# A change to a kernel

A Trainium2 kernel in raw Bass. Each change is traced through the code before it is run; then its result is given, and at the end why.

## The inputs

From the reference program:

~~~python
kernel_name = 'mk_macaron_d1_jaxref_r4_6a38c8'
~~~

The reference program's inputs, by name, type and shape:

~~~text
L0_attn_resid: float32 [2, 1024, 1024]
L0_attn_Wq: float32 [1024, 1024]
L0_attn_Wk: float32 [1024, 256]
L0_attn_Wv: float32 [1024, 256]
L0_attn_Wo: float32 [1024, 1024]
L0_ffn_gate_w: float32 [8, 1024]
L0_ffn_base_w: float32 [1024, 1024]
L0_ffn_base_b: float32 [1024]
L0_ffn_lora_A: float32 [8, 16, 1024]
L0_ffn_lora_B: float32 [8, 1024, 16]
~~~

## The kernel

This version passes the check below. Parts that the changes do not touch are left out, as marked.

~~~python
from contextlib import ExitStack
import numpy as np
import concourse.bass as bass
from concourse import mybir
F32 = mybir.dt.float32
F32R = mybir.dt.float32r
BF16 = mybir.dt.bfloat16
U32 = mybir.dt.uint32
ALU = mybir.AluOpType
ACT = mybir.ActivationFunctionType
P = 128
B, T, D = 2, 1024, 1024
N = B * T
KC = D // P
NT = N // P
HALF = 512
NH, NKV, DH = 32, 8, 32
G = NH // NKV
NG = B * NKV
E, R = 8, 16
ER = E * R
WIDE = D + ER + E
# ... lines 23 to 29 left out
def wait_apart(eng, sem, value, passed):
    eng.wait_ge(sem, value)
    eng.sem_inc(passed, 1)
def ffn_weights(nc, ctx, name):
    def pair(n, shape):
        return [ctx.enter_context(nc.sbuf_tensor(f"{name}_{n}_{part}", shape, F32R)) for part in ("hi", "lo")]
    return {"wt": pair("wt", [P, KC, WIDE]),
# ... lines 37 to 43 stand in the diff
    with ExitStack() as ctx:
        def sb(n, shape, dt):
            return ctx.enter_context(nc.sbuf_tensor(f"{name}_{n}", shape, dt))
        def sem(n):
            return ctx.enter_context(nc.semaphore(f"{name}_{n}"))
# ... lines 49 to 55 stand in the diff
            wo_hi, wo_lo = attn["wo"]
            ctxT = [sb("ctxT", [P, 2, KC, P], F32R), attn["first_ctx"]]
        x_ring = sb("x_ring", [P, 4, D], F32)
        half_bias = sb("half_bias", [P, D], F32)
        h = sb("h", [P, D], F32)
# ... lines 61 to 63 left out
        mv = sb("mv", [P, 2], F32)
        std = sb("std", [P, 1], F32)
        rstd = sb("rstd", [P, 1], F32)
        eps = sb("eps", [P, 1], F32)
# ... lines 68 to 77 left out
        wf2 = sb("wf2", [P, E], F32)
        w_full = sb("w_full", [P, E, 1], F32)
# ... lines 80 to 86 stand in the diff
        PARTS = [slice(0, 400), slice(400, 800), slice(800, D)]
        def part_ps(part, par):
            return ps[:, 2 + part + (par if part == 2 else 0), 0:PARTS[part].stop - PARTS[part].start]
        def gl_ps(par, a, z):
            at = D - PARTS[2].start
            return ps[:, 4 + par, at + a:at + z]
        first_ps = ps[:, 2:4, :]
        wo_ps = ps[:, 6:8, :]
        lowT_ps = ps[:, 0, 0:P]
        last_lora_ps = ps[:, 1, 0:D - PARTS[2].start]
        pair_ps = [[ps[:, 2, 0:400], ps[:, 3, 0:400], ps[:, 4, 0:WIDE - 800]],
                   [ps[:, 6, 0:400], ps[:, 7, 0:400], ps[:, 5, 0:WIDE - 800]]]
        def added_ps(part, t, par):
            if prep and isinstance(t, int) and t == 1:
                return pair_ps[1][part] if part < 2 else ps[:, 2, 0:D - PARTS[2].start]
            return part_ps(part, par) if part < 2 else last_lora_ps
# ... lines 103 to 125 stand in the diff
        w_hi_done = sem("w_hi_done")
        w_lo_done = sem("w_lo_done")
        ln_step = sem("ln_step")
        std_ready = sem("std_ready")
        h_ready = sem("h_ready")
        h_turned = sem("h_turned")
# ... lines 132 to 145 left out
        stored = [sem(f"stored{s}") for s in range(4)]
        def x_wait(eng, i, u):
            eng.wait_ge(x_loaded[u % 4], (i + u // 4) * 16 + 16)
        def first_tile(t):
            return isinstance(t, int) and t == 0
        def load_x(eng, t, s):
            eng.dma_start(x_ring[:, s, :], x_src[bass.ds(t * P, P), :]).then_inc(x_loaded[s], 16)
        def load_bias(eng):
            eng.dma_start(half_bias[:], base_b.rearrange("(a n) -> a n", a=1).broadcast_to([P, D])).then_inc(bias_loaded, 16)
        def load_ctx(eng, t, par):
            for part, src in enumerate((attn["ctx_hi"], attn["ctx_lo"])):
                eng.dma_start(ctxT[par][:, part, :, :].bitcast(F32), src[bass.ds(t, 1), :, :, :].rearrange("t c p n -> p (t c) n")).then_inc(ctx_loaded[par], 16)
        def run_tiles(eng, step):
            for u in range(2 if prep else 0, 4):
                step(0, u, u, 3)
            with eng.Fori(1, NT // 4 - 1, 1) as i:
                for u in range(4):
# ... lines 163 to 168 stand in the diff
        @block.sync
        def _(sp):
            if prep:
# ... lines 172 to 178 stand in the diff
            if prep:
                for c in range(KC + 1):
                    if c == 1:
                        load_x(sp, 1, 1)
                    if c in RAW_FREE:
                        sp.wait_ge(w_lo_done, RAW_FREE[c])
# ... lines 185 to 193 stand in the diff
            if attn:
# ... lines 195 to 202 stand in the diff
            def step(i, t, u, more):
                if attn and more >= 2 and not first_tile(t):
                    sp.wait_ge(wo_done, 2 * t + 2)
                    load_ctx(sp, t + 2, u % 2)
                if more >= 3:
# ... lines 208 to 213 stand in the diff
                    half = slice((u % 2) * P // 2, (u % 2 + 1) * P // 2)
                    sp.dma_start(prep["copy"]["wt"][bass.ds(2 * i + u // 2, 1), half, :].rearrange("c p n -> (c p) n"),
                                 prep["ffn_w"][bass.ds(2 * i + u // 2, 1), half, :].rearrange("c p n -> (c p) n")).then_inc(copy_stored, 16)
                sp.wait_ge(ffn_added, 3 * t + 6)
                sp.dma_start(x_dst[bass.ds(t * P, P), :], x_ring[:, u, :]).then_inc(stored[u], 16)
            if prep:
# ... lines 220 to 222 left out
            for s in range(4):
                sp.wait_ge(stored[s], 16 * (NT // 4) + (16 if s == 3 else 0))
            if prep:
                sp.wait_ge(copy_stored, 16 * (1 + NT))
# ... lines 227 to 242 left out
        def _(pe):
# ... lines 244 to 258 left out
            def turn_h(t):
                pe.wait_ge(h_ready, t + 1)
                pe.wait_ge(hT_lo_done, t)
                if not isinstance(t, int) or t > 0:
                    pe.wait_ge(lowT_lo_done, t)
                    pe.wait_ge(ffn_added, 3 * t)
                for c in range(KC):
                    last = pe.transpose(hT_ps[:, c, :], h[:, c * P:(c + 1) * P], ident[:])
                last.then_inc(h_turned, 1)
            def base(t, par, part, landing=False):
# ... lines 269 to 276 left out
                for c in range(KC):
                    if landing:
                        pe.wait_ge(w_lo_done, c + 1)
                    last = split_products(pe, out, hT_hi[:, par, c, :], hT_lo[:, par, c, :],
# ... lines 281 to 283 left out
            def pair_chunk(t, c, parts):
                pe.wait_ge(hT_lo_done, t + 1)
                pe.wait_ge(w_lo_done, c + 1)
                for part in parts:
                    cols = slice(PARTS[part].start, WIDE if part == 2 else PARTS[part].stop)
                    last = split_products(pe, pair_ps[t][part], hT_hi[:, t, c, :], hT_lo[:, t, c, :],
# ... lines 290 to 303 left out
            def project(t, u, banks, added):
                par = u % 2
                pe.wait_ge(ctx_loaded[par], 32 * (t // 2) + 32)
                for half in range(2):
                    if added is not None:
                        pe.wait_ge(wo_added, added + half)
                    cols = slice(half * HALF, (half + 1) * HALF)
                    for c in range(KC):
                        last = split_products(pe, banks[:, half, :], ctxT[par][:, 0, c, :], ctxT[par][:, 1, c, :],
                                              wo_hi[:, c, cols], wo_lo[:, c, cols], c == 0, c == KC - 1)
# ... lines 314 to 320 stand in the diff
                turn_h(0)
            if prep:
# ... lines 323 to 325 left out
                turn_h(1)
# ... lines 327 to 356 left out
            def step(i, t, u, more):
# ... lines 358 to 361 left out
                if attn and more >= 2 and not first_tile(t):
# ... lines 363 to 367 left out
            run_tiles(pe, step)
# ... lines 369 to 375 stand in the diff
                    act.activation(bt_hi[:], raw_view(c)[:, 0:D], ACT.Copy, scale=2.0).then_inc(w_hi_done, 1)
# ... lines 377 to 385 left out
            def high_hT(t, par):
                act.wait_ge(h_turned, t + 1)
                act.activation(hT_hi[:, par, :, :], hT_ps, ACT.Copy).then_inc(hT_hi_done, 1)
            def deviation(t):
                act.wait_ge(ln_step, 4 * t + 3)
# ... lines 391 to 397 stand in the diff
                    act.activation(bt_hi[:], bt_lo[:].bitcast(F32), ACT.Copy, scale=2.0).then_inc(w_hi_done, 1)
            if prep:
                act.activation(spare[:], eps[:], ACT.Sqrt)
            deviation(0)
            if prep:
# ... lines 403 to 430 left out
            def step(i, t, u, more):
# ... lines 432 to 434 left out
                    high_hT(t + 1, (u + 1) % 2)
# ... lines 436 to 441 stand in the diff
        @block.vector
        def _(dve):
            def low_weight(c):
                dve.wait_ge(w_hi_done, c + 1)
                if c < KC:
                    dve.scalar_tensor_tensor(wt_lo[:, c, :], raw_view(c), 0.5, wt_hi[:, c, :].bitcast(F32),
                                             ALU.mult, ALU.subtract).then_inc(w_lo_done, 1)
                else:
                    dve.scalar_tensor_tensor(bt_lo[:], raw_view(c)[:, 0:D], 2.0, bt_hi[:].bitcast(F32),
                                             ALU.mult, ALU.subtract).then_inc(w_lo_done, 1)
            def moments(i, t, u):
                x = x_ring[:, u % 4, :]
                if attn is None:
                    x_wait(dve, i, u)
                else:
                    dve.wait_ge(wo_added, 2 * t + 4)
                for half in range(2):
                    dve.bn_stats(stats[:, half, :], x[:, half * HALF:(half + 1) * HALF]).then_inc(ln_step, 1)
                wait_apart(dve, ln_step, 4 * t + 2, passed)
                dve.bn_aggr(mv[:], stats[:, :, :].rearrange("p a b -> p (a b)")).then_inc(ln_step, 1)
            def normalize(t, u):
                dve.wait_ge(std_ready, t + 1)
                dve.reciprocal(rstd[:], std[:]).then_inc(ln_step, 1)
                dve.wait_ge(ln_step, 4 * t + 4)
                dve.wait_ge(h_turned, t)
                dve.tensor_scalar(h[:], x_ring[:, u % 4, :], mv[:, 0:1], rstd[:, 0:1], ALU.subtract, ALU.mult).then_inc(h_ready, 1)
            def low_hT(t, par):
                dve.wait_ge(hT_hi_done, t + 1)
                dve.tensor_tensor(hT_lo[:, par, :, :], hT_ps, hT_hi[:, par, :, :].bitcast(F32),
                                  ALU.subtract).then_inc(hT_lo_done, 1)
            def routing(t, par):
# ... lines 473 to 485 left out
                dve.tensor_tensor(w2[:], expgap[:], w1[:], ALU.mult).then_inc(route, 1)
                dve.tensor_scalar(wf1[:], expert[:], idx_f[:, 0:1], w1[:, 0:1], ALU.is_equal, ALU.mult).then_inc(route, 1)
                dve.wait_ge(route, ROUTE * t + 8)
                dve.tensor_scalar(wf2[:], expert[:], idx_f[:, 1:2], w2[:, 0:1], ALU.is_equal, ALU.mult).then_inc(route, 1)
# ... lines 490 to 493 left out
                dve.tensor_tensor(low_s[:].rearrange("p (e r) -> p e r", r=R),
                                  gl_ps(par, 0, ER).rearrange("p (e r) -> p e r", r=R),
                                  w_full[:].broadcast_to([P, E, R]), ALU.mult).then_inc(low_ready, 1)
            def add_projection(i, t, u, banks=wo_ps):
                x_wait(dve, i, u)
                for half in range(2):
                    cols = slice(half * HALF, (half + 1) * HALF)
# ... lines 501 to 506 stand in the diff
            def low_landed(c):
                dve.wait_ge(w_hi_done, c + 1)
                lo, hi, scale = (wt_lo[:, c, :], wt_hi[:, c, :], 0.5) if c < KC else (bt_lo[:], bt_hi[:], 2.0)
                dve.scalar_tensor_tensor(lo, lo.bitcast(F32), scale, hi.bitcast(F32), ALU.mult, ALU.subtract).then_inc(w_lo_done, 1)
            if attn:
                dve.wait_ge(const_loaded, CONSTS)
                add_projection(0, 0, 0, first_ps)
            def low_lowT(t):
                dve.wait_ge(lowT_hi_done, t + 1)
                dve.tensor_tensor(lowT_lo[:], turned_low(t), lowT_hi[:].bitcast(F32), ALU.subtract).then_inc(lowT_lo_done, 1)
# ... lines 517 to 564 left out
            def step(i, t, u, more):
                routing(t, u % 2)
                if more >= 1:
                    low_hT(t + 1, (u + 1) % 2)
                low_lowT(t)
                if more >= 2:
# ... lines 571 to 579 stand in the diff
    WRAW = 4
    NO = KC + KV // P
    with ExitStack() as ctx:
        def sb(n, shape, dt):
            return ctx.enter_context(nc.sbuf_tensor(f"qkv_{n}", shape, dt))
        def sem(n):
            return ctx.enter_context(nc.semaphore(f"qkv_{n}"))
        wq_hi, wq_lo = wq
        wkv_hi = sb("wkv_hi", [P, KC, 2 * KV], F32R)
        wkv_lo = sb("wkv_lo", [P, KC, 2 * KV], F32R)
# ... lines 590 to 597 stand in the diff
        rstd = sb("rstd", [P, 1], F32)
# ... lines 599 to 617 stand in the diff
        ln_step = sem("ln_step")
        std_ready = sem("std_ready")
        h_ready = sem("h_ready")
        h_turned = sem("h_turned")
# ... lines 622 to 634 left out
        k_rows = scr["k_hi"].rearrange("n r t -> (n r) t"), scr["k_lo"].rearrange("n r t -> (n r) t")
        block = ctx.enter_context(nc.Block())
        def run_chunks(eng, step):
            with eng.Fori(0, B - 1, 1) as b:
                for ch in range(NCH):
                    step(b, ch, True)
            for ch in range(NCH):
# ... lines 642 to 653 stand in the diff
                if j >= WRAW:
# ... lines 655 to 666 stand in the diff
            pe.sem_inc(v_copied, 2)
            for first_free in (hT_lo_done, h_turned, v_done, ln_step):
# ... lines 669 to 688 stand in the diff
                    g = ch * NO + o
                    if o == KC:
# ... lines 691 to 694 left out
                    for c in range(KC):
                        last = split_products(pe, ps[:, 2 + g % 4, :], wh[:, c, cols], wl[:, c, cols],
                                              hT_hi[:, ch, c, :], hT_lo[:, ch, c, :], c == 0, c == KC - 1)
                    last.then_inc(proj_done, 1)
                    if more and o % 2 == 1 and o // 2 < TC:
                        turn_h(b, (ch + 1) * TC + o // 2)
                for s in range(TC):
                    t = ch * TC + s
                    pe.wait_ge(v_copied, b * (NCH * TC) + (t + 1))
                    for c in range(KC):
                        tok = slice(s * P, (s + 1) * P)
                        last = split_products(pe, ps[:, 6 + t % 2, 0:KV], hT_hi[:, ch, c, tok], hT_lo[:, ch, c, tok],
# ... lines 707 to 710 left out
        def _(act):
            def deviation(b, t):
                act.wait_ge(ln_step, b * (4 * NCH * TC) + (4 * t + 4))
                act.activation(std[:], mv[:, 1:2], ACT.Sqrt, bias=eps[:, 0:1]).then_inc(std_ready, 1)
# ... lines 715 to 723 left out
            def store_out(b, g):
# ... lines 725 to 728 left out
                for part, buf in enumerate((rope_hi, rope_lo)):
                    q_group = scr[("q_hi", "q_lo")[part]][bass.ds(b * NKV + o % KC, 1), ch, :, :]
                    rows = q_group.rearrange("n r t -> (n r) t") if o < KC \
                        else k_rows[part][bass.ds(b * KV + (o - KC) * P, P), cols]
                    act.dma_start(rows, buf[:, g % 2, :].bitcast(F32)).then_inc(out_stored[g % 2], 16)
            def store_v(b, t):
                act.wait_ge(v_copied, b * (NCH * TC) + (t + 3))
# ... lines 736 to 745 stand in the diff
                act.activation(wkv_hi[:, j, :], wkv_raw[:, j % WRAW, :], ACT.Copy).then_inc(wkv_hi_done, 1)
            def step(b, ch, more):
                act.wait_ge(v_done, b * (NCH * TC) + (ch * TC + 1))
                for o in range(NO):
                    g = ch * NO + o
                    if more and o % 2 == 0 and o // 2 < TC:
                        deviation(b, (ch + 1) * TC + o // 2)
# ... lines 753 to 794 left out
        def _(dve):
            def moments(b, t):
                dve.wait_ge(x_loaded[t % 2], b * (NCH * TC * 8) + 16 * (t // 2 + 1))
                dve.wait_ge(ln_step, 4 * (b * (NCH * TC) + t) + 1)
                for half in range(2):
                    dve.bn_stats(stats[:, half, :], x_ring[:, t % 2, half * HALF:(half + 1) * HALF]).then_inc(ln_step, 1)
                dve.wait_ge(h_ready, b * (NCH * TC) + (t + 2))
                wait_apart(dve, ln_step, 4 * (b * (NCH * TC) + t) + 3, passed)
                dve.bn_aggr(mv[:], stats[:, :, :].rearrange("p a b -> p (a b)")).then_inc(ln_step, 1)
            def normalize(b, t):
                tile = b * (NCH * TC) + t
                dve.wait_ge(std_ready, tile + 1)
# ... lines 807 to 813 stand in the diff
                dve.wait_ge(hT_hi_done, b * (NCH * TC) + (t + 1))
                dve.tensor_tensor(hT_lo[at], hT_ps, hT_hi[at].bitcast(F32), ALU.subtract).then_inc(hT_lo_done, 1)
            def rope_sum(b, g):
                dve.wait_ge(sin_done, b * (NCH * NO) + (g + 1))
                dve.wait_ge(cos_done, b * (NCH * NO) + (g + 5))
# ... lines 819 to 829 stand in the diff
                for o in range(NO):
                    g = ch * NO + o
                    bank = ps[:, 2 + g % 4, :]
                    if more and o % 2 == 0 and o // 2 < TC:
                        moments(b, (ch + 1) * TC + o // 2)
                        normalize(b, (ch + 1) * TC + o // 2)
                    dve.wait_ge(proj_done, b * (NCH * NO) + (g + 1))
                    wait_apart(dve, rope_done, b * (NCH * NO) + (g + 1), passed)
                    dve.stream_shuffle(rot[:, g % 2, :], bank, swap).then_inc(swapped, 1)
                    dve.wait_ge(lo_done, b * (NCH * NO) + (g + 1))
                    dve.tensor_tensor(rope[:, g % 2, :], bank, cos[:, cols], ALU.mult).then_inc(cos_done, 1)
                    if o >= 1:
                        rope_sum(b, g - 1)
                    if more and o % 2 == 1 and o // 2 < TC:
# ... lines 844 to 850 stand in the diff
    SLOTS = 3
    BANKS = 3
    PROBS = 4
    AHEAD = 2
    KROWS = 3 * DH
    MASK = HALF + P
# ... lines 857 to 862 left out
    with ExitStack() as ctx:
        def sb(n, shape, dt):
            return ctx.enter_context(nc.sbuf_tensor(f"at_{n}", shape, dt))
        def sem(n):
            return ctx.enter_context(nc.semaphore(f"at_{n}"))
# ... lines 868 to 871 left out
        probs = sb("probs", [P, PROBS, G, HALF], F32)
        row_max = sb("row_max", [P, 2, G, QH], F32)
        part_max = sb("part_max", [P, G, QH], F32)
        neg_hi = sb("neg_hi", [G * QH, 2, P], F32R)
# ... lines 876 to 882 stand in the diff
        recip = sb("recip", [P, HALF], F32)
        ctxn = sb("ctxn", [P, 2, HALF], F32)
        ctx_hi = sb("ctx_hi", [P, 2, HALF], F32R)
        ctx_lo = sb("ctx_lo", [P, 2, HALF], F32R)
        wo_raw = sb("wo_raw", [P, PIECE], F32)
        slot_ps = [ps[:, b, :] for b in range(SLOTS)]
# ... lines 889 to 892 left out
        passed = sem("passed")
        const_loaded = sem("const_loaded")
        const_ready = sem("const_ready")
        early_loaded = sem("early_loaded")
# ... lines 897 to 926 left out
        rows = [("row", i, g, c) for i in range(NQ) for c in range(i // QH + 1) for g in range(G)]
# ... lines 928 to 936 left out
        for it, wgt in zip(first, weight):
# ... lines 938 to 966 left out
        def steps(eng, step):
# ... lines 968 to 972 left out
            for n in range(RING * loops + 1, NG):
# ... lines 974 to 981 stand in the diff
                    sp.dma_start(dst[:, heads, :].bitcast(F32),
                                 q_src[part][bass.ds(n, 1), :, heads, :].rearrange("n d g t -> (n d) g t")).then_inc(loaded, 16)
            def load_k(n, nm, loaded):
                for row, part in enumerate(("k_hi", "k_lo", "k_hi")):
                    sp.dma_start(ks[row * DH:(row + 1) * DH, nm, :].bitcast(F32),
                                 scr[part][bass.ds(n, 1), :, :].rearrange("n d t -> (n d) t")).then_inc(loaded, 16)
            def load_v(n, nm):
                sp.dma_start(vs[:, nm, :, :],
                             scr["v"][bass.ds(n, 1), :, :].rearrange("n (j p) d -> p (n j) d", p=P)).then_inc(stacks_loaded[nm], 16)
# ... lines 991 to 994 left out
            def load_rows(nm, half, q):
                sp.wait_ge(slot_read, q + (SLOTS + 1))
                for row, src in enumerate((neg_hi, neg_lo)):
                    dst = qs[KROWS + row:KROWS + row + 1, nm, half, :, :].rearrange("p g t -> p (g t)")
# ... lines 999 to 1002 left out
            def store(n, half):
                sp.wait_ge(clo_done, 2 * n + (half + 3))
                b, kv = n // NKV, n % NKV
                for buf, name in ((ctx_hi, "ctx_hi"), (ctx_lo, "ctx_lo")):
                    dst = scr[name][bass.ds(b * NQ + half * QH, QH), bass.ds(kv, 1), :, :].rearrange("t k p n -> p (t k) n")
# ... lines 1008 to 1093 left out
        def _(pe):
            for count, start in ((slot_read, SLOTS), (exp_done, BANKS), (unit_done, PROBS), (sum_copied, 1), (sum_turned, 1), (recipT_done, 1),
                                 (ctx_copied, 1), (recip_done, 1), (mult_done, 1), (rows_loaded[0], 16),
                                 (rows_loaded[1], 16), (ctx_stored[0], 16), (ctx_stored[1], 16)):
# ... lines 1098 to 1104 stand in the diff
                if it[0] == "turn":
                    pe.transpose(out[0:G * QH, 0:P], row_max[:, it[1], :, :].rearrange("p g q -> p (g q)"),
                                 ident[:]).then_inc(slot_filled, 1)
# ... lines 1108 to 1110 left out
                pe.matmul(out[:, 0:keys], qs[0:KROWS, nm, i // QH, g, (i % QH) * P:(i % QH + 1) * P],
                          ks[0:KROWS, nm, c * HALF:c * HALF + keys], start=True, stop=True).then_inc(slot_filled, 1)
# ... lines 1113 to 1120 left out
            def products(n, nm, u):
# ... lines 1122 to 1130 left out
                for g in range(G):
                    last = pe.matmul(ctx_ps[g * DH:(g + 1) * DH, at], vs[:, nm, j, :], probs[:, u % PROBS, g, 0:z - a],
# ... lines 1133 to 1136 left out
                if u not in ADDED:
                    for g in range(G):
                        last = pe.matmul(sum_ps[g * DH:(g + 1) * DH, at], ones[:], probs[:, u % PROBS, g, 0:z - a],
                                         start=first_sum, stop=u in LAST)
                if u == SUMMED:
                    pe.wait_ge(added_done, (len(ADDED) - 1) * (n + 1))
                    for g in range(G):
                        last = pe.matmul(sum_ps[g * DH:(g + 1) * DH, :], ones[:], added[:, g, :], start=False, stop=False)
# ... lines 1145 to 1228 left out
            steps(act, step)
            high(NG - 1, 1)
# ... lines 1231 to 1237 stand in the diff
                    dve.wait_ge(neg_hi_done, 2 * n + (it[1] + 1))
                    dve.scalar_tensor_tensor(neg_lo[:, it[1], :], slot_ps[slot][0:G * QH, 0:P], -1.0,
                                             neg_hi[:, it[1], :].bitcast(F32), ALU.mult, ALU.subtract).then_inc(slot_read, 1)
# ... lines 1241 to 1246 left out
                whole = c == half
# ... lines 1248 to 1254 left out
            def reciprocal(n, half):
                chunk = 2 * n + (half + 1)
                dve.wait_ge(recipT_done, chunk)
                wait_apart(dve, sum_copied, chunk + 1, passed)
                dve.transpose(sumT[:].rearrange("p c n -> p (c n)"), sums[:]).then_inc(sum_turned, 1)
                dve.wait_ge(recip_done, chunk)
                dve.wait_ge(sum_turned, chunk + 1)
                dve.reciprocal(recipT[:], sumT[:, :, 0:1]).then_inc(recipT_done, 1)
                dve.wait_ge(mult_done, chunk)
                wait_apart(dve, recipT_done, chunk + 1, passed)
                dve.transpose(recip[:], recipT[:].broadcast_to([P, HALF // DH, DH])).then_inc(recip_done, 1)
# ... lines 1266 to 1277 left out
def build(nc, ins, consts, out):
    x = ins["L0_attn_resid"].rearrange("b t d -> (b t) d")
    y = out.rearrange("b t d -> (b t) d")
    raw = {k: ins[k] for k in ("ffn_w", "ffn_bt")}
    base_b = ins["L0_ffn_base_b"]
    attn_w = {k: ins["L0_attn_" + k] for k in ("Wk", "Wv")}
    x1 = nc.dram_tensor("x1", (N, D), F32).ap()
    scr = {k: nc.dram_tensor(f"scr_{k}", shape, dt).ap() for k, shape, dt in (
        ("q_hi", (NG, T // HALF, G * DH, HALF), F32), ("q_lo", (NG, T // HALF, G * DH, HALF), F32),
# ... lines 1287 to 1304 stand in the diff
    freq = f(1.0 / (2.0 * np.pi)) * np.power(f(500000.0), -idx)
    factor, lo, hi, length = 32.0, 1.0, 4.0, 2048
# ... lines 1307 to 1315 left out
    return {"identity": np.eye(P, dtype=f), "expert": np.tile(np.arange(E, dtype=f), (P, 1)),
            "rope_cos": np.tile(cos, (P // DH, 1)), "rope_sin": np.tile(sin, (P // DH, 1)),
            "score_mask": above}
def laid_out(inputs):
    ins = {k: np.asarray(a) for k, a in inputs.items()}
# ... lines 1321 to 1325 left out
def kernel(**inputs):
# ... lines 1327 to 1329 left out
    arrays, ins, consts = {}, {}, {}
# ... lines 1331 to 1339 left out
~~~

## The check

Each version is built for the chip and then run in the instruction-level simulator with its race detector on. The run must end, and the outputs must be finite and agree with the reference within bounds. A version can fail by a data race, a semaphore race, a deadlock, NaN or inf, wrong values, a read of memory that it has not written, or a refusal by the build. The simulator fills memory that was never written with NaN and refuses most reads of bytes that still belong to an earlier tile.

## Change 1, to the kernel above

~~~diff
--- before.py
+++ after.py
@@ -37,7 +37,7 @@
             "bt": pair("bt", [P, D])}
 def flat(tile):
     return tile[:, :, :].rearrange("p c n -> p (c n)") if len(tile.shape) == 3 else tile[:, :]
-def ffn_stage(nc, name, x_src, x_dst, base_b, consts, prep=None, attn=None):
+def ffn_stage(nc, name, x_src, x_dst, base_b, consts, ident, chunk_loaded, prep=None, attn=None):
     RAW = 3
     WARM = 16
     PIECE = KC * D // NT
@@ -49,7 +49,12 @@
         fw = ffn_weights(nc, ctx, name)
         (wt_hi, wt_lo), (bt_hi, bt_lo) = fw["wt"], fw["bt"]
         if prep:
-            raw = sb("raw", [P, RAW, WIDE], F32)
+            early = prep["early"]
+            raw = flat(early)
+            early_stats = sb("early_stats", [P, 2, 6], F32)
+            early_mv = sb("early_mv", [P, 2], F32)
+            early_std = sb("early_std", [P, 1], F32)
+            early_rstd = sb("early_rstd", [P, 1], F32)
             wq_raw = sb("wq_raw", [P, 2, PIECE], F32)
             wq_hi, wq_lo = prep["wq"]
         if attn:
@@ -80,7 +85,6 @@
         low_s = sb("low_s", [P, ER], F32)
         lowT_hi = sb("lowT_hi", [P, P], F32R)
         lowT_lo = sb("lowT_lo", [P, P], F32R)
-        ident = sb("ident", [P, P], F32)
         expert = sb("expert", [P, E], F32)
         ps = attn["ps"] if attn else ctx.enter_context(nc.psum_tensor(f"{name}_ps", [P, 8, HALF], F32))
         hT_ps = ps[:, 0:2, :].rearrange("p a (c n) -> p (a c) n", n=P)
@@ -103,23 +107,28 @@
         def turned_low(t):
             return ps[:, 3, 0:P] if prep and isinstance(t, int) and t == 1 else lowT_ps
         def raw_view(c):
-            return flat(x_ring[:, 2:4, :])[:, 0:WIDE] if c == 3 else raw[:, (0, 1, 2, None, 0, 1, 2, 0, 1)[c], :]
+            if c == 3:
+                return flat(x_ring[:, 2:4, :])[:, 0:WIDE]
+            s = (0, 1, 2, None, 0, 1, 2, 0, 1)[c]
+            return raw[:, s * WIDE:(s + 1) * WIDE]
         RAW_FREE = {4: 1, 5: 2, 6: 3, 7: 5, 8: 6}
         x_loaded = [sem(f"x_loaded{s}") for s in range(4)]
         if prep:
-            raw_loaded = [sem(f"raw_loaded{c}") for c in range(KC + 1)]
             copy_stored = sem("copy_stored")
+            early_loaded = sem("early_loaded")
+            early_step = sem("early_step")
+            early_std_ready = sem("early_std_ready")
             wq_loaded = [sem(f"wq_loaded{s}") for s in range(2)]
             wq_hi_done = sem("wq_hi_done")
             wq_lo_done = sem("wq_lo_done")
         if attn:
-            w_loaded = [sem(f"w_loaded{c}") for c in range(KC + 1)]
             ctx_loaded = [sem(f"ctx_loaded{s}") for s in range(2)]
             wo_done = sem("wo_done")
             wo_added = sem("wo_added")
         passed = sem("passed")
         const_loaded = sem("const_loaded")
-        ident_loaded = sem("ident_loaded")
+        if prep:
+            ident_loaded = sem("ident_loaded")
         CONSTS = 16
         eps_set = sem("eps_set")
         bias_loaded = sem("bias_loaded")
@@ -163,6 +172,8 @@
                     step(i, 4 * i + u, u, 3)
             for u in range(4):
                 step(NT // 4 - 1, NT - 4 + u, u, 3 - u)
+        def early_tile(t):
+            return t - (NT - 4) if prep and isinstance(t, int) and t >= NT - 4 else None
         def wq_piece(part, i, u):
             return flat((wq_hi, wq_lo)[part])[:, bass.ds((4 * i + u) * PIECE, PIECE)]
         block = ctx.enter_context(nc.Block())
@@ -172,7 +183,6 @@
                 sp.dma_start(ident[:], consts["identity"]).then_inc(ident_loaded, 16)
             load_x(sp, 0, 0)
             if attn:
-                sp.dma_start(ident[:], consts["identity"]).then_inc(ident_loaded, 16)
                 load_ctx(sp, 2, 0)
                 load_x(sp, 1, 1)
                 sp.dma_start(expert[:], consts["expert"]).then_inc(const_loaded, 16)
@@ -185,9 +195,9 @@
                     if c == KC - 1:
                         load_x(sp, 2, 2)
                     if c < KC:
-                        sp.dma_start(raw_view(c), prep["ffn_w"][c, :, :]).then_inc(raw_loaded[c], 16)
+                        sp.dma_start(raw_view(c), prep["ffn_w"][c, :, :]).then_inc(chunk_loaded[c], 16)
                     else:
-                        sp.dma_start(raw_view(c)[:, 0:D], prep["ffn_bt"]).then_inc(raw_loaded[c], 16)
+                        sp.dma_start(raw_view(c)[:, 0:D], prep["ffn_bt"]).then_inc(chunk_loaded[c], 16)
                     if c == 3:
                         sp.dma_start(expert[:], consts["expert"]).then_inc(const_loaded, 16)
                 load_bias(sp)
@@ -195,8 +205,8 @@
                 for c in range(KC):
                     if c == 5:
                         load_x(sp, 2, 2)
-                    sp.dma_start(wt_lo[:, c, :].bitcast(F32), attn["ffn_w"][c, :, :]).then_inc(w_loaded[c], 16)
-                sp.dma_start(bt_lo[:].bitcast(F32), attn["ffn_bt"]).then_inc(w_loaded[KC], 16)
+                    sp.dma_start(wt_lo[:, c, :].bitcast(F32), attn["ffn_w"][c, :, :]).then_inc(chunk_loaded[c], 16)
+                sp.dma_start(bt_lo[:].bitcast(F32), attn["ffn_bt"]).then_inc(chunk_loaded[KC], 16)
                 load_bias(sp)
             if prep:
                 sp.dma_start(prep["copy"]["bt"], prep["ffn_bt"]).then_inc(copy_stored, 16)
@@ -208,6 +218,9 @@
                     s = (u + 3) % 4
                     sp.wait_ge(stored[s], (i + (u + 3) // 4) * 16 + (16 if s == 3 else 0))
                     load_x(sp, t + 3, s)
+                if early_tile(t) is not None:
+                    sp.wait_ge(stored[u], 16 + (16 if u == 3 else 0))
+                    sp.dma_start(early[:, u, :], x_dst[u * P:(u + 1) * P, :]).then_inc(early_loaded, 16)
                 if prep:
                     sp.wait_ge(wq_lo_done, 4 * i + (u + 1))
                     sp.dma_start(wq_raw[:, u % 2, :], prep["Wq"][bass.ds((2 * i + u // 2) * P, P), (u % 2) * PIECE:(u % 2 + 1) * PIECE]).then_inc(wq_loaded[u % 2], 16)
@@ -314,7 +327,6 @@
                     last.then_inc(wo_done, 1)
             if attn:
                 project(1, 1, wo_ps, None)
-                pe.wait_ge(ident_loaded, 16)
                 turn_h(0)
                 project(2, 2, first_ps, 2 + 1)
             else:
@@ -369,7 +381,7 @@
         @block.scalar
         def _(act):
             def high_weight(c):
-                act.wait_ge(raw_loaded[c], 16)
+                act.wait_ge(chunk_loaded[c], 16)
                 if c < KC:
                     act.activation(wt_hi[:, c, :], raw_view(c), ACT.Copy, scale=0.5).then_inc(w_hi_done, 1)
                 else:
@@ -391,7 +403,7 @@
                 act.activation(std[:], mv[:, 1:2], ACT.Sqrt, bias=eps[:, 0:1]).then_inc(std_ready, 1)
             act.wait_ge(eps_set, 1)
             def high_landed(c):
-                act.wait_ge(w_loaded[c], 16)
+                act.wait_ge(chunk_loaded[c], 32)
                 if c < KC:
                     act.activation(wt_hi[:, c, :], wt_lo[:, c, :].bitcast(F32), ACT.Copy, scale=0.5).then_inc(w_hi_done, 1)
                 else:
@@ -436,6 +448,9 @@
                 high_lowT(t)
                 if more >= 2:
                     deviation(t + 2)
+                if early_tile(t) is not None:
+                    act.wait_ge(early_step, 4 * u + 3)
+                    act.activation(early_std[:], early_mv[:, 1:2], ACT.Sqrt, bias=eps[:, 0:1]).then_inc(early_std_ready, 1)
                 if prep:
                     high_wq(i, u)
             run_tiles(act, step)
@@ -501,6 +516,17 @@
                     dve.wait_ge(wo_done, 2 * t + half + 1)
                     dve.tensor_tensor(x_ring[:, u % 4, cols], banks[:, half, :], x_ring[:, u % 4, cols],
                                       ALU.add).then_inc(wo_added, 1)
+            def early_norm(j):
+                tile = early[:, j, :]
+                dve.wait_ge(early_loaded, 16 * (j + 1))
+                for half in range(2):
+                    dve.bn_stats(early_stats[:, half, :], tile[:, half * HALF:(half + 1) * HALF]).then_inc(early_step, 1)
+                wait_apart(dve, early_step, 4 * j + 2, passed)
+                dve.bn_aggr(early_mv[:], early_stats[:, :, :].rearrange("p a b -> p (a b)")).then_inc(early_step, 1)
+                dve.wait_ge(early_std_ready, j + 1)
+                dve.reciprocal(early_rstd[:], early_std[:]).then_inc(early_step, 1)
+                dve.wait_ge(early_step, 4 * j + 4)
+                dve.tensor_scalar(tile, tile, early_mv[:, 0:1], early_rstd[:, 0:1], ALU.subtract, ALU.mult)
             def layer_norm(i, t, u):
                 moments(i, t, u)
                 normalize(t, u)
@@ -571,9 +597,11 @@
                     if attn and not first_tile(t):
                         add_projection(i, t + 2, u + 2)
                     layer_norm(i, t + 2, u + 2)
+                if early_tile(t) is not None:
+                    early_norm(u)
                 add_ffn(t, u)
             run_tiles(dve, step)
-def qkv_stage(nc, x_src, wq, w, consts, scr):
+def qkv_stage(nc, x_src, wq, early, w, consts, ident, scr):
     NCH = T // HALF
     TC = HALF // P
     KV = NKV * DH
@@ -590,8 +618,8 @@
         wkv_raw = sb("wkv_raw", [P, WRAW, 2 * KV], F32)
         hT_hi = sb("hT_hi", [P, NCH, KC, HALF], F32R)
         hT_lo = sb("hT_lo", [P, NCH, KC, HALF], F32R)
-        x_ring = sb("x_ring", [P, 2, D], F32)
-        h = sb("h", [P, D], F32)
+        x_ring = early[:, 0:2, :]
+        h = early[:, 2, :]
         stats = sb("stats", [P, 2, 6], F32)
         mv = sb("mv", [P, 2], F32)
         std = sb("std", [P, 1], F32)
@@ -599,19 +627,18 @@
         eps = sb("eps", [P, 1], F32)
         cos = sb("cos", [P, T], F32)
         sin = sb("sin", [P, T], F32)
-        rot = sb("rot", [P, 2, HALF], F32)
+        rot = early[:, 3, :].rearrange("p (a n) -> p a n", n=HALF)
         rope = sb("rope", [P, 2, HALF], F32)
         rope_hi = sb("rope_hi", [P, 2, HALF], F32R)
         rope_lo = sb("rope_lo", [P, 2, HALF], F32R)
         v_out = sb("v_out", [P, 2, KV], F32)
-        ident = sb("ident", [P, P], F32)
         ps = ctx.enter_context(nc.psum_tensor("qkv_ps", [P, 8, HALF], F32))
         turned_ps = [ps[:, 2 * i:2 * i + 2, :].rearrange("p a (c n) -> p (a c) n", n=P) for i in range(2)]
         wkv_loaded = [sem(f"wkv_loaded{s}") for s in range(WRAW)]
         x_loaded = [sem(f"x_loaded{s}") for s in range(2)]
         passed = sem("passed")
         const_loaded = sem("const_loaded")
-        CONSTS = 3 * 16
+        CONSTS = 2 * 16
         eps_set = sem("eps_set")
         wkv_hi_done = sem("wkv_hi_done")
         wkv_lo_done = sem("wkv_lo_done")
@@ -642,12 +669,9 @@
                 step(B - 1, ch, ch + 1 < NCH)
         @block.sync
         def _(sp):
-            sp.dma_start(ident[:], consts["identity"]).then_inc(const_loaded, 16)
             def load_x(t, slot):
                 sp.wait_ge(h_ready, t + 1)
                 sp.dma_start(x_ring[:, slot, :], x_src[bass.ds(t * P, P), :]).then_inc(x_loaded[slot], 16)
-            for t in range(TC):
-                load_x(t, t % 2)
             sp.dma_start(cos[:], consts["rope_cos"]).then_inc(const_loaded, 16)
             sp.dma_start(sin[:], consts["rope_sin"]).then_inc(const_loaded, 16)
             for j in range(KC):
@@ -655,12 +679,17 @@
                     sp.wait_ge(wkv_lo_done, j - WRAW + 1)
                 for cols, src in ((slice(0, KV), w["Wk"]), (slice(KV, 2 * KV), w["Wv"])):
                     sp.dma_start(wkv_raw[:, j % WRAW, cols], src[j * P:(j + 1) * P, :]).then_inc(wkv_loaded[j % WRAW], 16)
+            sp.wait_ge(h_turned, TC + 1)
             with sp.Fori(TC // 2, NT // 2, 1) as i:
                 for slot in range(2):
                     load_x(2 * i + slot, slot)
         @block.tensor
         def _(pe):
-            pe.sem_inc(h_ready, 2)
+            pe.sem_inc(h_ready, 2 + TC)
+            pe.sem_inc(ln_step, 4 * TC)
+            pe.sem_inc(std_ready, TC)
+            for loaded in x_loaded:
+                pe.sem_inc(loaded, 16 * TC // 2)
             pe.sem_inc(cos_done, 4)
             pe.sem_inc(rope_done, 2)
             pe.sem_inc(lo_done, 2)
@@ -669,20 +698,20 @@
                 pe.sem_inc(first_free, 1)
             for first_free in out_stored + v_stored:
                 pe.sem_inc(first_free, 16)
-            pe.wait_ge(const_loaded, 16)
-            def turn_h(b, t, early=False):
+            def turn_h(b, t, first_tiles=False):
                 tile = b * (NCH * TC) + t
                 pe.wait_ge(h_ready, tile + 3)
-                if not early:
+                if not first_tiles:
                     pe.wait_ge(hT_lo_done, tile + 1)
                 elif t:
                     pe.wait_ge(hT_lo_done, t)
-                hT_ps = turned_ps[t % 2 if early else 0]
+                hT_ps = turned_ps[t % 2 if first_tiles else 0]
+                rows = early[:, t, :] if first_tiles else h
                 for c in range(KC):
-                    last = pe.transpose(hT_ps[:, c, :], h[:, c * P:(c + 1) * P], ident[:])
+                    last = pe.transpose(hT_ps[:, c, :], rows[:, c * P:(c + 1) * P], ident[:])
                 last.then_inc(h_turned, 1)
             for t in range(TC):
-                turn_h(0, t, early=True)
+                turn_h(0, t, first_tiles=True)
             def step(b, ch, more):
                 pe.wait_ge(hT_lo_done, b * (NCH * TC) + ((ch + 1) * TC + 1))
                 for o in range(NO):
@@ -736,10 +765,7 @@
                 dst = scr["v"][bass.ds(b * NKV, NKV), t * P:(t + 1) * P, :].rearrange("n t d -> t n d")
                 act.dma_start(dst, v_out[:, t % 2, :].rearrange("p (n d) -> p n d", d=DH)).then_inc(v_stored[t % 2], 16)
             act.wait_ge(eps_set, 1)
-            deviation(0, 0)
             for t in range(TC):
-                if t + 1 < TC:
-                    deviation(0, t + 1)
                 high_hT(0, t, early=True)
             for j in range(KC):
                 act.wait_ge(wkv_loaded[j % WRAW], 32 * (j // WRAW + 1))
@@ -807,7 +833,7 @@
                 dve.reciprocal(rstd[:], std[:]).then_inc(ln_step, 1)
                 dve.wait_ge(ln_step, 4 * tile + 5)
                 dve.wait_ge(h_turned, tile + 1)
-                dve.tensor_scalar(h[:], x_ring[:, t % 2, :], mv[:, 0:1], rstd[:, 0:1], ALU.subtract, ALU.mult).then_inc(h_ready, 1)
+                dve.tensor_scalar(h, x_ring[:, t % 2, :], mv[:, 0:1], rstd[:, 0:1], ALU.subtract, ALU.mult).then_inc(h_ready, 1)
             def low_hT(b, t, early=False):
                 hT_ps = turned_ps[t % 2 if early else 0]
                 at = (slice(None), (t // TC) % NCH, slice(None), slice((t % TC) * P, (t % TC + 1) * P))
@@ -819,11 +845,7 @@
                 dve.tensor_tensor(rope[:, g % 2, :], rope[:, g % 2, :], rot[:, g % 2, :], ALU.add).then_inc(rope_done, 1)
             swap = [(i + DH // 2) % DH for i in range(DH)]
             for t in range(TC):
-                moments(0, t)
-                normalize(0, t)
-                if t:
-                    low_hT(0, t - 1, early=True)
-            low_hT(0, TC - 1, early=True)
+                low_hT(0, t, early=True)
             dve.wait_ge(const_loaded, CONSTS)
             def step(b, ch, more):
                 cols = slice(ch * HALF, (ch + 1) * HALF)
@@ -844,7 +866,7 @@
                         low_hT(b, (ch + 1) * TC + o // 2)
                 rope_sum(b, ch * NO + NO - 1)
             run_chunks(dve, step)
-def attention_stage(nc, consts, scr, wo, wo_src, first_ctx, ps):
+def attention_stage(nc, consts, ident, scr, wo, wo_src, first_ctx, ps):
     NQ = T // P
     QH = NQ // 2
     RING = 3
@@ -876,7 +898,6 @@
         neg_lo = sb("neg_lo", [G * QH, 2, P], F32R)
         added = sb("added", [P, G, HALF], F32)
         score_mask = sb("score_mask", [P, MASK], F32)
-        ident = sb("ident", [P, P], F32)
         sums = sb("sums", [P, HALF], F32)
         sumT = sb("sumT", [P, HALF // DH, DH], F32)
         recipT = sb("recipT", [P, HALF // DH, 1], F32)
@@ -974,8 +995,7 @@
                 step(n, n % RING, (n + 1) // RING, min(NG - 1 - n, 2))
         @block.sync
         def _(sp):
-            for dst, k in ((ident[:], "identity"), (score_mask[:, MASK - P:MASK], "score_mask")):
-                sp.dma_start(dst, consts[k]).then_inc(const_loaded, 16)
+            sp.dma_start(score_mask[:, MASK - P:MASK], consts["score_mask"]).then_inc(const_loaded, 16)
             def load_q(n, nm, heads, loaded):
                 for row, part in enumerate((0, 0, 1)):
                     dst = qs[row * DH:(row + 1) * DH, nm, :, :, :].rearrange("p h g t -> p (h g) t")
@@ -1098,7 +1118,7 @@
                 pe.sem_inc(count, start)
             pe.sem_inc(stacks_loaded[0], 3 * 16)
             pe.wait_ge(const_ready, 3)
-            pe.wait_ge(const_loaded, 32)
+            pe.wait_ge(const_loaded, 16)
             def slot_item(it, nm, q, slot, all_read=False):
                 pe.wait_ge(slot_read, q + (SLOTS if all_read else 1))
                 out = slot_ps[slot]
@@ -1231,7 +1251,7 @@
         @block.vector
         def _(dve):
             dve.memset(ks[KROWS:KROWS + 2, :, :].bitcast(F32), 1.0).then_inc(const_ready, 1)
-            dve.wait_ge(const_loaded, 32)
+            dve.wait_ge(const_loaded, 16)
             dve.wait_ge(const_ready, 3)
             def slot_item(it, n, q, slot):
                 if it[0] == "turn":
@@ -1287,18 +1307,23 @@
         ("k_hi", (NG, DH, T), F32), ("k_lo", (NG, DH, T), F32), ("v", (NG, T, DH), F32),
         ("ctx_hi", (NT, NKV, P, P), F32), ("ctx_lo", (NT, NKV, P, P), F32))}
     copy = {k: nc.dram_tensor(f"copy_{k}", shape, F32).ap() for k, shape in (("wt", (KC, P, WIDE)), ("bt", (P, D)))}
+    whole = ExitStack()
+    ident = whole.enter_context(nc.sbuf_tensor("ident", [P, P], F32))
+    chunk_loaded = [whole.enter_context(nc.semaphore(f"chunk_loaded{c}")) for c in range(KC + 1)]
     with ExitStack() as ctx:
         wq = [ctx.enter_context(nc.sbuf_tensor(f"wq_{part}", [P, KC, D], F32R)) for part in ("hi", "lo")]
-        ffn_stage(nc, "f1", x, x1, base_b, consts, prep={"wq": wq, "Wq": ins["L0_attn_Wq"], "copy": copy, **raw})
-        qkv_stage(nc, x1, wq, attn_w, consts, scr)
+        early = ctx.enter_context(nc.sbuf_tensor("early", [P, 4, D], F32))
+        ffn_stage(nc, "f1", x, x1, base_b, consts, ident, chunk_loaded, prep={"wq": wq, "early": early, "Wq": ins["L0_attn_Wq"], "copy": copy, **raw})
+        qkv_stage(nc, x1, wq, early, attn_w, consts, ident, scr)
     with ExitStack() as ctx:
         wo = [ctx.enter_context(nc.sbuf_tensor(f"wo_{part}", [P, KC, D], F32R)) for part in ("hi", "lo")]
         first_ctx = ctx.enter_context(nc.sbuf_tensor("first_ctx", [P, 2, KC, P], F32R))
         ps = ctx.enter_context(nc.psum_tensor("ps", [P, 8, HALF], F32))
-        attention_stage(nc, consts, scr, wo, ins["wo_rows"], first_ctx, ps)
-        ffn_stage(nc, "f2", x1, y, base_b, consts,
+        attention_stage(nc, consts, ident, scr, wo, ins["wo_rows"], first_ctx, ps)
+        ffn_stage(nc, "f2", x1, y, base_b, consts, ident, chunk_loaded,
                   attn={"wo": wo, "first_ctx": first_ctx, "ps": ps, "ffn_w": copy["wt"], "ffn_bt": copy["bt"],
                         "ctx_hi": scr["ctx_hi"], "ctx_lo": scr["ctx_lo"]})
+    whole.close()
 def shape_constants():
     f = np.float32
     idx = np.arange(0, DH, 2, dtype=f) / f(DH)
~~~

### Trace

1. Hunks in order.
 - `ffn_stage` takes `ident` and `chunk_loaded`.
 - `raw` becomes `flat(early)`, and four small `early_*` tensors appear.
 - The per-stage `ident` goes, and `raw_view` slices by `s * WIDE`.
 - `raw_loaded` and `w_loaded` become `chunk_loaded`. `early_loaded`, `early_step` and `early_std_ready` are new. `ident_loaded` exists only under `prep`.
 - `early_tile(t)` selects tiles 12..15. SP reloads x1 tiles 0..3 into `early`, ACT takes their deviation, DVE normalizes them.
 - `high_landed` waits 32.
 - In qkv, `x_ring`, `h` and `rot` become views of `early`. The first four loads, moments and deviations go, and the pre-increments grow by the counts of the first TC tiles. SP waits `h_turned`, and `turn_h` reads `early[:, t, :]`.
 - In attention, `ident` goes and the `const_loaded` waits fall to 16.
 - `build` holds `ident`, `chunk_loaded` and `early` in outer scopes.

2. Raw slots. WIDE = 1024+128+8 = 1160, so three slots take 3480 of the 4096 elements of `early`. Slices 0..1160, 1160..2320 and 2320..3480 are disjoint. `RAW_FREE` still guards reuse: chunk 4 waits `w_lo_done` 1, chunk 7 waits 5.

3. Does the first reload overwrite a chunk still being read? At t=12 SP has passed `sp.wait_ge(ffn_added, 3 * t + 6)` for t=11. DVE's additions follow PE products that need every `w_lo_done`. Each `low_weight` waited `w_hi_done`, so the ACT and DVE reads of `raw` are over.

4. Is x1 tile u in DRAM when SP reads it? Slot 3 carries an extra 16, as the final wait shows. For u=0 the wait is `stored[0]` 16, for u=3 it is `stored[3]` 32. Could a later store supply part of that count? Loading tile 12 at t=9 (i=2, u=1, s=0) already waited (2+1)*16 = 48 on `stored[0]`. Tile 15, loaded at t=12, waited 3*16+16 = 64 on `stored[3]`. Every early store is complete before the reload.

5. `early_loaded` is one semaphore for four DMAs, and the Trainium skill's DMA page warns that two in flight can fill each other's count. SP issues reload 1 at t=13 only after `ffn_added` 3*12+6 = 42. DVE reaches that in `add_ffn(12)`, which stands after `early_norm(0)` and its wait of 16. Never more than one is in flight.

6. Counts in `early_norm(j)`: two `bn_stats` (4j+2), `bn_aggr` (4j+3), reciprocal (4j+4).
 - j=0: the aggregate waits 2, ACT waits 3, DVE waits `early_std_ready` 1, then `early_step` 4.
 - j=3: 14, 15, 4 and 16.
 - Each same-engine read of a fresh result is behind a wait, so the stale-scalar hazard on the VectorE page is covered.
 - ACT rewriting `early_std` for j+1 waits 4j+7, after the reciprocal's 4j+4.
 - The unsignalled `tensor_scalar` reads `early_mv` before the next `bn_aggr`, which first waits for the next two `bn_stats`, issued on DVE after that `tensor_scalar`. It is in place over exactly the same elements, so the partial-overlap danger of two-port mode does not arise.

7. Can the new waits form a cycle? SP at t=12 issues the reload before its `wq_lo_done` wait. DVE runs routing, low parts, layer norm (t=12, 13 only), `early_norm`, `add_ffn`. ACT runs `deviation(t + 2)` before the early wait, so layer norm is fed first. `high_wq` follows, and its low half lies in omitted lines. The reload's own wait needs only earlier stores. No cycle shows.

8. The last `tensor_scalar` writes `early[:, 3, :]` without an increment, and PE reads it in the next stage. `add_ffn(15)` follows it on DVE with increments, and SP waits all stores. The end of the Block lies between the two stages, the same boundary over which `wq` is handed. Ordering rests on that boundary.

9. `chunk_loaded`: f1 brings each to 16 and ACT waits 16. f2's single DMA per chunk brings it to 32, and `high_landed` waits 32. The semaphores stay allocated in `whole`, so nobody else receives them. The two generations are separated by whole stages.

10. qkv pre-increments, TC=4.
 - `h_ready` = 6: `turn_h(0..3)` waits 3..6. Moments of tile 4 wait 6.
 - `ln_step` = 16+1 = 17: tile 4 waits 17, its stats reach 19 (wait 19), aggregate 20 (ACT waits 20), reciprocal 21 (wait 21).
 - `std_ready` = 4, wait 5.
 - `x_loaded` = 32, wait 16*(2+1) = 48.
 - Tile 8 (b=0, t=8) waits 16*(4+1) = 80 on slot 0: 32 plus loads of 4, 6 and 8 gives 80.
 Could an increment from PE arrive late and race? The last `ln_step` and `h_turned` increments come after the others in PE's list. DVE's 17 and SP's `h_turned` 5 cover them.

11. Aliases in `early`. SP's load of tile 4 into slot 0 waits `h_turned` TC+1 = 5, meaning all four transposes. `normalize(0, 4)` writes `h` = slot 2 after `h_turned` 5. `stream_shuffle` writes `rot` = slot 3 after `proj_done` 1, and PE projects only after its turns. Tile 6 reuses slot 0 after `h_ready` 7, tile 4's normalization.

12. Turned banks: t=2 waits `hT_lo_done` 2 and t=3 waits 3, against a start of 1. Low parts 0 and 1 have therefore drained. The first projection waits 5 before touching bank 2. Local `early=True` arguments of `high_hT` and `low_hT` shadow only a flag there, while `turn_h` was renamed and sees the tensor. Slicing an access pattern again is already done by `flat(x_ring[:, 2:4, :])`.

13. `ident` is loaded in f1, and later stages only read it. The prep wait on `ident_loaded` is in omitted lines, and the removed one stood under `attn`. qkv's loads of `cos` and `sin` total 32 = CONSTS. Attention's one printed constant DMA gives 16, and both printed waits say 16.

14. Space in f1, bytes per partition, taking the omitted `hT_hi`/`hT_lo` as 16384 from their use:
 - wt 74240, bt 8192, wq 65536, early 16384, wq_raw 4096
 - x_ring 16384, bias 4096, h 4096, hT 16384
 - lowT 1024, ident 512, low_s 512
 The sum is 211456 against about 212,800, leaving about 1,300. The small tensors, some twenty of at most 48 bytes, fit even at 32-byte rounding. The omitted declarations at 68 to 77 appear by their uses to be routing scalars. qkv adds 65536+16384+512+32768+8192+65536+8192+12288+2048 = 211456, the same as before the change.

15. Values: tiles 0..3 of x1 get the same (x − mean)·rstd from the same Sqrt form. The two `eps` settings are omitted, but both serve a plain layer norm.

16. Weighing: no fault follows from the printed lines. Remaining risks are the narrow f1 space and the omitted waits. The riskiest new access is SP's load into slot 0 of `early` in qkv, closed by `sp.wait_ge(h_turned, TC + 1)`. The reload of x1 is closed by the `stored[u]` wait. The forecast is a pass.

Verdict before the run: it passes the check (chance of passing: 86 in 100).

### Result

The version passed the check. It also gave the right result on a Trainium2 chip.

## Why change 1 passed

A near version failed with a semaphore race:

~~~text
SemaphoreRace: PE (I-2841) waits for semaphore $157 qkv_const_loaded >= 16, which can be met by SP (I-2768) (incremented it to 16) and also by SP (I-2770) (incremented it to 48): on hardware the wait may pass after either.
~~~

From that version to this one (the hunks that bear on the fault; 16 others are left out):

~~~diff
--- before.py
+++ after.py
@@ -606,5 +602,5 @@
                 add_ffn(t, u)
             run_tiles(dve, step)
-def qkv_stage(nc, x_src, wq, early, w, consts, scr):
+def qkv_stage(nc, x_src, wq, early, w, consts, ident, scr):
     NCH = T // HALF
     TC = HALF // P
@@ -637,5 +633,4 @@
         rope_lo = sb("rope_lo", [P, 2, HALF], F32R)
         v_out = sb("v_out", [P, 2, KV], F32)
-        ident = sb("ident", [P, P], F32)
         ps = ctx.enter_context(nc.psum_tensor("qkv_ps", [P, 8, HALF], F32))
         turned_ps = [ps[:, 2 * i:2 * i + 2, :].rearrange("p a (c n) -> p (a c) n", n=P) for i in range(2)]
@@ -644,5 +639,5 @@
         passed = sem("passed")
         const_loaded = sem("const_loaded")
-        CONSTS = 3 * 16
+        CONSTS = 2 * 16
         eps_set = sem("eps_set")
         wkv_hi_done = sem("wkv_hi_done")
@@ -675,5 +670,4 @@
         @block.sync
         def _(sp):
-            sp.dma_start(ident[:], consts["identity"]).then_inc(const_loaded, 16)
             def load_x(t, slot):
                 sp.wait_ge(h_ready, t + 1)
@@ -705,5 +699,4 @@
             for first_free in out_stored + v_stored:
                 pe.sem_inc(first_free, 16)
-            pe.wait_ge(const_loaded, 16)
             def turn_h(b, t, first_tiles=False):
                 tile = b * (NCH * TC) + t
@@ -1317,17 +1308,21 @@
         ("ctx_hi", (NT, NKV, P, P), F32), ("ctx_lo", (NT, NKV, P, P), F32))}
     copy = {k: nc.dram_tensor(f"copy_{k}", shape, F32).ap() for k, shape in (("wt", (KC, P, WIDE)), ("bt", (P, D)))}
+    whole = ExitStack()
+    ident = whole.enter_context(nc.sbuf_tensor("ident", [P, P], F32))
+    chunk_loaded = [whole.enter_context(nc.semaphore(f"chunk_loaded{c}")) for c in range(KC + 1)]
     with ExitStack() as ctx:
         wq = [ctx.enter_context(nc.sbuf_tensor(f"wq_{part}", [P, KC, D], F32R)) for part in ("hi", "lo")]
         early = ctx.enter_context(nc.sbuf_tensor("early", [P, 4, D], F32))
-        ffn_stage(nc, "f1", x, x1, base_b, consts, prep={"wq": wq, "early": early, "Wq": ins["L0_attn_Wq"], "copy": copy, **raw})
-        qkv_stage(nc, x1, wq, early, attn_w, consts, scr)
+        ffn_stage(nc, "f1", x, x1, base_b, consts, ident, chunk_loaded, prep={"wq": wq, "early": early, "Wq": ins["L0_attn_Wq"], "copy": copy, **raw})
+        qkv_stage(nc, x1, wq, early, attn_w, consts, ident, scr)
     with ExitStack() as ctx:
         wo = [ctx.enter_context(nc.sbuf_tensor(f"wo_{part}", [P, KC, D], F32R)) for part in ("hi", "lo")]
         first_ctx = ctx.enter_context(nc.sbuf_tensor("first_ctx", [P, 2, KC, P], F32R))
         ps = ctx.enter_context(nc.psum_tensor("ps", [P, 8, HALF], F32))
-        attention_stage(nc, consts, scr, wo, ins["wo_rows"], first_ctx, ps)
-        ffn_stage(nc, "f2", x1, y, base_b, consts,
+        attention_stage(nc, consts, ident, scr, wo, ins["wo_rows"], first_ctx, ps)
+        ffn_stage(nc, "f2", x1, y, base_b, consts, ident, chunk_loaded,
                   attn={"wo": wo, "first_ctx": first_ctx, "ps": ps, "ffn_w": copy["wt"], "ffn_bt": copy["bt"],
                         "ctx_hi": scr["ctx_hi"], "ctx_lo": scr["ctx_lo"]})
+    whole.close()
 def shape_constants():
     f = np.float32
~~~

The change removes the four early qkv loads from SP's list, which is where it could break. In the original kernel `const_loaded` also had three DMAs, and PE waited for 16. The load of tile 3 stood before the `cos` DMA and waited `h_ready` 4, so `normalize(0, 1)` had to finish. That needs `h_turned` 2, a PE transpose issued after PE's wait. PE had therefore always passed on the identity alone.

The near version dropped those loads but kept `pe.wait_ge(const_loaded, 16)`. The message says the wait can be met by I-2768 (count 16) and also by I-2770 (count 48). These are likely the identity DMA and the `sin` DMA. The rule comes from the message. The Trainium skill's DMA page agrees that DMAs in flight on one semaphore fill each other's count, so PE could transpose with a partly landed identity.

Here `ident` lives in `whole` and is loaded once in f1. PE's wait and the third DMA are gone. The remaining printed wait is `dve.wait_ge(const_loaded, CONSTS)` with `CONSTS = 2 * 16`, the full total of `cos` and `sin`, so no printed wait asks for a partial count. The identity's own wait in f1 is in left-out lines.

The trace in hindsight. The forecast was right. Step 13 comes nearest to deciding it: identity loaded in f1, `cos` and `sin` totalling 32 = CONSTS. It never traces qkv's removed `pe.wait_ge(const_loaded, 16)`, which step 1 omits too, nor that dropping the four loads would have made that wait ambiguous. Step 10 is false in "The last `ln_step` and `h_turned` increments come after the others": the `out_stored` and `v_stored` increments follow them. The counts it needs do precede them. The space sums of step 14 recount to 211456 each. Steps 7, 13, 14 and 15 rest partly on left-out lines; step 8 rests on the Block boundary. The pass settles the doubts about fit and handover in the simulator, and the chip result was right.

To carry over. When DMAs or waits are removed from an issuing queue, check every partial-count wait on a semaphore that several DMAs share: the removed waits may have been what kept the later DMAs from being issued before that wait passed.
